# A change to a kernel

A Trainium2 kernel in Tile for eight cores. Each change is traced through the code before it is run; then its result is given, and at the end why.

## The reference

~~~python
import numpy as np
import jax
import jax.numpy as jnp
def _softmax(x, axis=-1):
    return jax.nn.softmax(x, axis=axis)
def _gelu(x):
    return jax.nn.gelu(x, approximate=True)
def _silu(x):
    return jax.nn.silu(x)
def _sigmoid(x):
    return jax.nn.sigmoid(x)
def _layernorm(x, axis=-1, eps=1e-05):
    m = jnp.mean(x, axis=axis, keepdims=True)
    v = jnp.var(x, axis=axis, keepdims=True)
    return (x - m) / jnp.sqrt(v + eps)
def _scatter_add(tgt, idx, src, axis=0):
    return tgt.at[idx].add(src)
def _segment_sum(src, seg, n):
    return jax.ops.segment_sum(src, seg, n)
kernel_name = 'mk_adj_resnorm_d2_adj_r2_b9aadf'
def setup_float32(seed: int=0):
    np.random.seed(seed)
    _w = jnp.asarray
    def _rec_inputs():
        import jax
        import jax.numpy as jnp
        _gk = jax.random.key(0)
        x = 7.22e-05 + 1 * jax.random.normal(jax.random.fold_in(_gk, 1), (16, 512, 256), jnp.float32)
        _a = jax.random.bernoulli(jax.random.fold_in(_gk, 2), 0.00390625, (16, 512, 512))
        _a = jnp.logical_or(_a, jnp.swapaxes(_a, -1, -2))
        _a = jnp.logical_or(_a, jnp.eye(512, dtype=bool))
        _af = _a.astype(jnp.float32)
        _af = _af * jax.random.uniform(jax.random.fold_in(_gk, 3), (16, 512, 512), jnp.float32, 0.05, 1)
        adj = _af
        return (x, adj)
    x, adj = _rec_inputs()
    def _L0_gnn_setup():
        import jax, jax.numpy as jnp
        import numpy as np
        key = jax.random.key(0)
        k1, k2, k3 = jax.random.split(key, 3)
        B, N, F, D = (8, 1024, 256, 256)
        x = jax.random.normal(k1, (B, N, F), dtype=jnp.float32)
        a = jax.random.uniform(k2, (B, N, N), dtype=jnp.float32)
        kernel = jax.random.normal(k3, (F, D), dtype=jnp.float32) * (1.0 / np.sqrt(F))
        return {'x': x, 'a': a, 'kernel': kernel}
    _L0_gnn_all = _L0_gnn_setup()
    _L0_gnn_in = {k: v for k, v in _L0_gnn_all.items() if k in ('kernel',)}
    del _L0_gnn_all
    def _L1_gnn_setup():
        import jax, jax.numpy as jnp
        import numpy as np
        B, N, D = (8, 1024, 256)
        key = jax.random.key(0)
        ks = jax.random.split(key, 8)
        scale = 0.5 / np.sqrt(D)
        x = jax.random.normal(ks[0], (B, N, D), dtype=jnp.float32)
        adj = jax.random.uniform(ks[1], (B, N, N), dtype=jnp.float32)
        Wq_w = jax.random.normal(ks[2], (D, D), dtype=jnp.float32) * scale
        Wk_w = jax.random.normal(ks[3], (D, D), dtype=jnp.float32) * scale
        Wv_w = jax.random.normal(ks[4], (D, D), dtype=jnp.float32) * scale
        Wq_b = jnp.zeros((D,), dtype=jnp.float32)
        Wk_b = jnp.zeros((D,), dtype=jnp.float32)
        Wv_b = jnp.zeros((D,), dtype=jnp.float32)
        return {'x': x, 'adj': adj, 'Wq_w': Wq_w, 'Wq_b': Wq_b, 'Wk_w': Wk_w, 'Wk_b': Wk_b, 'Wv_w': Wv_w, 'Wv_b': Wv_b}
    _L1_gnn_all = _L1_gnn_setup()
    _L1_gnn_in = {k: v for k, v in _L1_gnn_all.items() if k in ('Wq_w', 'Wq_b', 'Wk_w', 'Wk_b', 'Wv_w', 'Wv_b')}
    del _L1_gnn_all
    return {'x': x, 'adj': adj, 'L0_gnn_kernel': _L0_gnn_in['kernel'], 'L1_gnn_Wq_w': _L1_gnn_in['Wq_w'], 'L1_gnn_Wq_b': _L1_gnn_in['Wq_b'], 'L1_gnn_Wk_w': _L1_gnn_in['Wk_w'], 'L1_gnn_Wk_b': _L1_gnn_in['Wk_b'], 'L1_gnn_Wv_w': _L1_gnn_in['Wv_w'], 'L1_gnn_Wv_b': _L1_gnn_in['Wv_b']}
def reference_float32(x, adj, L0_gnn_kernel, L1_gnn_Wq_w, L1_gnn_Wq_b, L1_gnn_Wk_w, L1_gnn_Wk_b, L1_gnn_Wv_w, L1_gnn_Wv_b):
    import jax
    import jax.numpy as jnp
    def _L0_gnn_ref(x, a, kernel):
        import jax, jax.numpy as jnp
        import numpy as np
        t = jnp.einsum('bnm,bmf->bnf', a, x)
        out = jnp.einsum('bnf,fd->bnd', t, kernel)
        out = jax.nn.relu(out)
        mask = (jnp.sum((x != 0).astype(jnp.float32), axis=-1, keepdims=True) > 0).astype(jnp.float32)
        return out * mask
    def _L1_gnn_ref(x, adj, Wq_w, Wq_b, Wk_w, Wk_b, Wv_w, Wv_b):
        import jax, jax.numpy as jnp
        import numpy as np
        B, N, D = (8, 1024, 256)
        query = jnp.einsum('bnd,od->bno', x, Wq_w) + Wq_b
        keyt = jnp.einsum('bnd,od->bno', x, Wk_w) + Wk_b
        value = jnp.einsum('bnd,od->bno', x, Wv_w) + Wv_b
        weight = jnp.einsum('bqd,bkd->bqk', query, keyt)
        weight = adj * jnp.exp(weight)
        weight = weight / jnp.sum(weight, axis=2, keepdims=True)
        return jnp.einsum('bqk,bkd->bqd', weight, value)
    x = _layernorm(x + _L0_gnn_ref(x, adj, L0_gnn_kernel), axis=-1)
    x = _layernorm(x + _L1_gnn_ref(x, adj, L1_gnn_Wq_w, L1_gnn_Wq_b, L1_gnn_Wk_w, L1_gnn_Wk_b, L1_gnn_Wv_w, L1_gnn_Wv_b), axis=-1)
    return x
_drawn_inputs = setup_float32
def setup_float32(seed=0):
    import zlib
    import numpy as np
    out = dict(_drawn_inputs(seed))
    spreads = {'L1_gnn_Wq_b': (0.0, 0.1), 'L1_gnn_Wk_b': (0.0, 0.1), 'L1_gnn_Wv_b': (0.0, 0.1)}
    factors = {}
    for name, (base, spread) in spreads.items():
        noise = np.random.default_rng([zlib.crc32(name.encode()), seed]).standard_normal(out[name].shape)
        drawn = base * np.exp(spread * noise) if base else spread * noise
        out[name] = jnp.asarray(drawn.astype(out[name].dtype))
    for name, factor in factors.items():
        out[name] = (out[name] * factor).astype(out[name].dtype)
    return out
def setup_inputs():
    return {k: jnp.asarray(v).astype(jnp.bfloat16) for k, v in setup_float32(0).items()}
def reference(**inputs):
    out = reference_float32(**{k: v.astype(jnp.float32) for k, v in inputs.items()})
    return jax.tree.map(lambda v: v.astype(jnp.bfloat16), out)
~~~

## The kernel

This version passes the check below.

~~~python
import contextlib
import concourse.tile as tile
from concourse import mybir
from concourse.masks import make_identity
from concourse.replica_groups import get_cc_xor_peer_info
BF = mybir.dt.bfloat16
F32 = mybir.dt.float32
U16 = mybir.dt.uint16
ALU = mybir.AluOpType
ACTF = mybir.ActivationFunctionType
ET = mybir.EngineType
P = 128
EPS = 1e-5
BIG = 1.0e36
LINKS = [(1,), (4, 5), (2, 3, 6, 7)]
PAIR = [(1, 4, 5), (2, 3, 6, 7)]
ALL = [(1, 4, 5, 2, 3, 6, 7)]
PIECES = [
    (0, 0, 1, LINKS, True),
    (0, 1, 2, LINKS, True),
    (0, 2, 3, LINKS, False),
    (0, 3, 4, LINKS, True),
    (1, 0, 1, LINKS, False),
    (1, 1, 2, PAIR, True),
    (1, 2, 3, LINKS, False),
    (1, 3, 4, LINKS, True),
]
STORES = [
    (0, None), (0, 0), (1, None), (0, 1), (0, 2), (1, 0), (1, 1), (1, 2), (2, 0), (3, None), (2, 1),
    (2, 2), (3, 0), (3, 1), (3, 2), (5, None), (4, 0), (4, 1), (4, 2), (5, 0), (5, 1), (6, 0), (7, None),
    (6, 1), (6, 2), (7, 0), (7, 1), (7, 2),
]
def input_shard_spec():
    ax = ("core_b", "core_a", "hbm")
    return {"x": (ax, None, None), "adj": (ax, None, None)}
def shard_of(r):
    return 4 * ((r >> 1) & 1) + 2 * (r >> 2) + (r & 1)
VBIAS = ()
SCHEDULE = """
T00:P T00y:P T01:P T00e:V T01y:P T01e:A G00:P M0x:V M0y:V M0w:V M0z:V G01:P G00e:A M0:G H00:P G01e:A H00q:A T10:P
H00e:V T10y:P T11:P T10e:A T11y:P M1x:V H01:P H01q:A H00s0:V H00s1:V u:P T11e:A A1:P H00g0:V G10:P H01e:V H00l0:A
H00g1:V ue:V H01s2:V H00l1:A H00n:G Ae1:A G11:P H01s3:V H00k0:V H00k1:V H00r:A G10e:A H01g2:V H01n:V H00a0:G
H01g3:V M1y:V H01l2:A M1w:V H01l3:A H00a1:G H10:P M1z:V H01k2:V H01k3:G H01r:A H10q:A G11e:A A0:P H01a3:V M1:G
X00:P H10e:V X00y:P Ae0:A H01b3:G wvT:P X00e:A H11:P H01a2:V H00b1:G H11q:A H10s0:V wvTe:A X01:P X01y:P H10s1:V
Z00:P H01b2:G X01e:A H10g1:V H10g0:V H11e:V V00:P H10l0:A H10l1:A Z01:P Z00e:A H10n:V H11s2:V V01:P H11s3:V
H10k1:G H10k0:G H10r:A Z01e:A H11g2:V H10a0:G H11g3:V S000:P H00b0:V V01e:V H10a1:G H11l2:A S001:P H11l3:A H11n:V
S000e:A V00e:V X10:P H10b1:G S011:P S001e:A S000m:V X10y:P H11k3:G H11k2:V H11r:A S010:P S011e:A S001m:V H11a3:G
X10e:V Y00:P S010e:A H11a2:G Y00y:P S011m:V Z10:P Y00i:V S010m:G Y00e:V Y01:P Z10e:A Y01y:P Y00s:V X11:P V10:P
Y01i:V Y00g:V Y01e:V Y00l:A Y00n:G Y02:P Y00k:G Y00r:A Y02y:P Y01s:V V10e:A Y00a:G X11y:P S100:P Y02i:V Y01g:V
X11e:A Y02e:V send0:G Y03:P Y01l:A Y03y:P Y02s:V Y01n:G Y01k:V Y01r:A S101:P S100e:A H11b3:V Y01a:G Y02g:V Y03i:V
V11:P Y02l:A Y03e:V S101e:A send1:G Y02n:V S100m:V Z11:P Y02k:V Y02r:A V11e:A S101m:V Y02a:G Y10:P Y03s:V Z11e:A
Y10y:P H10b0:V send2:G Y11:P Y03g:V Y10i:V Y11y:P Y03l:A Y03n:G Y10e:V S110:P Y03k:G Y03r:A Y11i:V Y03a:G Y11e:V
S111:P S110e:A Y10s:V send3:G Y11s:V S111e:A Y10n:V H11b2:G Y10g:V S110m:V Y10l:A Y11g:V Y10k:V S111m:V Y12:P
Y10r:A Y11n:G Y11l:A Y10a:V Y12y:P Y11r:A send4:G Y13:P Y11k:V Y12i:V Y11a:A Y13y:P Y12e:V send5:G Y12s:V Y12n:V
Y12g:V Y13i:V Y12l:A Y13e:V Y12k:V Y12r:A Y12a:V Y13s:V send6:G Y13n:V Y13g:V Y13l:A Y13k:G Y13r:A Y13a:V send7:G
"""
def kernel(tc, ins, outs):
    nc = tc.nc
    out = outs[0]
    x, adj = ins["x"], ins["adj"]
    PE, ACT, DVE, POOL = ET.PE, ET.Activation, ET.DVE, ET.Pool
    with contextlib.ExitStack() as es:
        cst = es.enter_context(tc.tile_pool(name="cst", bufs=1))
        psp = es.enter_context(tc.psum_pool(name="psp", bufs=8))
        def sbt(shape, dt, name):
            return cst.tile(shape, dt, name=name)
        def bank(shape, dt):
            return psp.tile(shape, dt, name="bank", tag="bank")
        warm = sbt([P, 512], BF, "warm")
        nc.vector.memset(warm[:], 0.0)
        ident = sbt([P, P], BF, "ident")
        make_identity(nc, ident[:])
        epst = sbt([P, 1], F32, "epst")
        nc.vector.memset(epst[:], EPS)
        adjs = [sbt([P, 4, 512], BF, f"adj{b}") for b in range(2)]
        xs = [sbt([P, 4, 256], BF, f"x{b}") for b in range(2)]
        ker, wq, wk, wv = (sbt([P, 2, 256], BF, n) for n in ("ker", "wq", "wk", "wv"))
        bq = sbt([P, 2], BF, "bq")
        bvb = sbt([P, 256], BF, "bvb")
        def ldadj(eng, b, j, n):
            eng.dma_start(out=adjs[b][:, j:j + n, :], in_=adj[b].rearrange("(p j) m -> p j m", j=4)[:, j:j + n, :])
        def ldx(eng, b):
            eng.dma_start(out=xs[b][:], in_=x[b].rearrange("(p j) f -> p j f", j=4))
        def ldw(eng, t, w):
            eng.dma_start(out=t[:], in_=w[:, :].rearrange("(o p) d -> p o d", p=P))
        with tc.manual_schedule(engines={ET.SP, ET.Activation}):
            nc.scalar.preload_act_table_set("natural_log_exp_and_others")
            for j in range(4):
                ldadj(nc.scalar if j % 2 else nc.sync, 0, j, 1)
            ldx(nc.sync, 0)
            ldw(nc.scalar, ker, ins["L0_gnn_kernel"])
            ldadj(nc.sync, 1, 0, 2)
            ldadj(nc.sync, 1, 2, 2)
            ldx(nc.sync, 1)
            ldw(nc.sync, wq, ins["L1_gnn_Wq_w"])
            ldw(nc.sync, wk, ins["L1_gnn_Wk_w"])
            ldw(nc.sync, wv, ins["L1_gnn_Wv_w"])
        nc.gpsimd.dma_start(out=bq[:], in_=ins["L1_gnn_Wq_b"][:].rearrange("(o p) -> p o", p=P))
        nc.gpsimd.dma_start(out=bvb[:], in_=ins["L1_gnn_Wv_b"][:].rearrange("(o d) -> o d", o=1).to_broadcast((P, 256)))
        recv = [sbt([P, 8, (j1 - j0) * 256], BF, f"recv{k}") for k, (b, j0, j1, *_) in enumerate(PIECES)]
        rows = {(b, j): recv[k][:, 0, (j - j0) * 256:(j - j0 + 1) * 256] for k, (b, j0, j1, *_) in enumerate(PIECES) for j in range(j0, j1)}
        lanes = [(k, n) for k, piece in enumerate(PIECES) for n in range(len(piece[3]))]
        A = sbt([P, 2, 256], BF, "A")
        u = sbt([P, 2], F32, "u")
        wvT = sbt([P, 2, 256], BF, "wvT")
        B = {}
        ops = {}
        pst = {}
        def batch_tiles(b):
            for n, sh, dt in (
                ("adjT", [P, 4, 512], BF), ("tT", [P, 2, 512], BF), ("h", [P, 4, 256], BF), ("x1", [P, 4, 256], BF),
                ("x1b", [P, 4, 256], BF), ("x1T", [P, 2, 512], BF), ("zT", [P, 2, 512], BF), ("V", [P, 4, 258], BF),
                ("E", [P, 4, 512], BF), ("PT", [P, 4, 512], BF), ("r", [P, 4, 256], BF),
                ("xa", [P, 4, P], U16), ("xnz", [P, 4], F32), ("zrow", [P, 4], F32), ("ri", [P, 4], F32), ("nm1", [P, 4], F32), ("nb1", [P, 4], F32), ("nb2", [P, 4], F32), ("nm2", [P, 4], F32),
                ("bs1", [P, 4, 6], F32), ("mv1", [P, 4, 2], F32), ("rs1", [P, 4], F32),
                ("bs2", [P, 4, 6], F32), ("mv2", [P, 4, 2], F32), ("rs2", [P, 4], F32),
            ):
                B[n, b] = sbt(sh, dt, f"{n}_{b}")
            nc.gpsimd.memset(B["V", b][:, :, 256:258], 1.0)
        for b in range(2):
            batch_tiles(b)
        def copy(e, dst, src):
            if e == "A":
                nc.scalar.copy(dst, src)
            else:
                nc.vector.tensor_copy(dst, src)
        def op(name):
            def put(fn):
                ops[name] = fn
            return put
        def weights():
            for dt in range(2):
                @op(f"A{dt}")
                def _(e, dt=dt):
                    ps = pst["A", dt] = bank([P, 512], F32)
                    for o in range(2):
                        nc.tensor.matmul(ps[:, :256], lhsT=wq[:, o, dt * P:(dt + 1) * P], rhs=wk[:, o, :], start=(o == 0), stop=(o == 1))
                @op(f"Ae{dt}")
                def _(e, dt=dt):
                    copy(e, A[:, dt, :], pst["A", dt][:, :256])
            @op("u")
            def _(e):
                ps = pst["u"] = bank([P, 512], F32)
                for dt in range(2):
                    for o in range(2):
                        nc.tensor.matmul(ps[:, dt:dt + 1], lhsT=wk[:, o, dt * P:(dt + 1) * P], rhs=bq[:, o:o + 1], start=(o == 0), stop=(o == 1))
            @op("ue")
            def _(e):
                copy(e, u[:], pst["u"][:, :2])
            @op("wvT")
            def _(e):
                ps = pst["wvT"] = bank([P, 2, 256], BF)
                for dt in range(2):
                    for o in range(2):
                        nc.tensor.transpose(ps[:, dt, o * P:(o + 1) * P], wv[:, o, dt * P:(dt + 1) * P], ident[:])
            @op("wvTe")
            def _(e):
                copy(e, wvT[:], pst["wvT"][:])
        def apply(e, dst, src, mv, nm, nb, rs):
            if e == "A":
                nc.scalar.activation(dst, src, ACTF.Identity, bias=nb, scale=rs)
            elif e == "G":
                nc.gpsimd.tensor_scalar(out=dst, in0=src, scalar1=nm, scalar2=rs, op0=ALU.add, op1=ALU.mult)
            else:
                nc.vector.tensor_scalar(out=dst, in0=src, scalar1=mv[:, 0:1], scalar2=rs, op0=ALU.subtract, op1=ALU.mult)
        def front(b):
            g = lambda n: B[n, b]
            av = adjs[b][:].rearrange("p j (m i) -> p j m i", i=4)
            xa = g("xa")
            @op(f"M{b}x")
            def _(e):
                xw = xs[b][:].bitcast(U16)
                nc.vector.tensor_tensor(out=xa[:], in0=xw[:, :, :P], in1=xw[:, :, P:], op=ALU.bitwise_or)
            @op(f"M{b}y")
            def _(e):
                nc.vector.tensor_tensor(out=xa[:, :, :64], in0=xa[:, :, :64], in1=xa[:, :, 64:], op=ALU.bitwise_or)
            @op(f"M{b}w")
            def _(e):
                nc.vector.tensor_scalar(out=xa[:, :, :64], in0=xa[:, :, :64], scalar1=0x7FFF, scalar2=None, op0=ALU.bitwise_and)
            @op(f"M{b}z")
            def _(e):
                nc.vector.tensor_reduce(out=g("xnz")[:], in_=xa[:, :, :64], axis=mybir.AxisListType.X, op=ALU.max)
            @op(f"M{b}")
            def _(e):
                eng = nc.gpsimd if e == "G" else nc.vector
                eng.tensor_scalar(out=g("zrow")[:], in0=g("xnz")[:], scalar1=0.0, scalar2=BIG, op0=ALU.is_equal, op1=ALU.mult)
                eng.tensor_scalar(out=g("zrow")[:], in0=g("zrow")[:], scalar1=EPS, scalar2=None, op0=ALU.add)
            for jp in range(2):
                sl, js = slice(jp * 256, (jp + 1) * 256), slice(2 * jp, 2 * jp + 2)
                for jj in range(2):
                    @op(f"T{b}{jp}" + "y" * jj)
                    def _(e, jp=jp, jj=jj):
                        if jj == 0:
                            pst["T", b, jp] = bank([P, 4, 256], BF)
                        for i in range(4):
                            nc.tensor.transpose(pst["T", b, jp][:, i, jj * P:(jj + 1) * P], av[:, 2 * jp + jj, :, i], ident[:])
                @op(f"T{b}{jp}e")
                def _(e, jp=jp, sl=sl):
                    copy(e, g("adjT")[:, :, sl], pst["T", b, jp][:])
                @op(f"G{b}{jp}")
                def _(e, jp=jp, sl=sl):
                    ps = pst["G", b, jp] = bank([P, 2, 256], F32)
                    for f in range(2):
                        for i in range(4):
                            nc.tensor.matmul(ps[:, f, :], lhsT=xs[b][:, i, f * P:(f + 1) * P], rhs=g("adjT")[:, i, sl], start=(i == 0), stop=(i == 3))
                @op(f"G{b}{jp}e")
                def _(e, jp=jp, sl=sl):
                    copy(e, g("tT")[:, :, sl], pst["G", b, jp][:])
                @op(f"H{b}{jp}")
                def _(e, jp=jp):
                    ps = pst["H", b, jp] = bank([P, 2, 256], F32)
                    for jj in range(2):
                        j = 2 * jp + jj
                        for f in range(2):
                            nc.tensor.matmul(ps[:, jj, :], lhsT=g("tT")[:, f, j * P:(j + 1) * P], rhs=ker[:, f, :], start=(f == 0), stop=(f == 1))
                @op(f"H{b}{jp}q")
                def _(e, jp=jp, js=js):
                    if f"H{b}{jp}e:G" in order:
                        nc.scalar.activation(g("h")[:, js, :], pst["H", b, jp][:], ACTF.Relu)
                @op(f"H{b}{jp}e")
                def _(e, jp=jp, js=js):
                    if e == "G":
                        nc.gpsimd.tensor_tensor(out=g("h")[:, js, :], in0=g("h")[:, js, :], in1=xs[b][:, js, :], op=ALU.add)
                    else:
                        nc.vector.scalar_tensor_tensor(out=g("h")[:, js, :], in0=pst["H", b, jp][:], scalar=0.0, in1=xs[b][:, js, :], op0=ALU.max, op1=ALU.add)
                for j in (2 * jp, 2 * jp + 1):
                    @op(f"H{b}{jp}l{j}")
                    def _(e, j=j):
                        nc.scalar.activation(g("rs1")[:, j:j + 1], g("mv1")[:, j, 1:2], ACTF.Ln, bias=g("zrow")[:, j:j + 1])
                @op(f"H{b}{jp}r")
                def _(e, js=js):
                    nc.scalar.activation(g("rs1")[:, js], g("rs1")[:, js], ACTF.Exp, scale=-0.5)
                @op(f"H{b}{jp}n")
                def _(e, jp=jp, js=js):
                    if any(f"H{b}{jp}a{j}:{x}" in order for x in "AG" for j in (2 * jp, 2 * jp + 1)):
                        (nc.gpsimd if e == "G" else nc.vector).tensor_scalar(out=g("nm1")[:, js], in0=g("mv1")[:, js, 0], scalar1=-1.0, scalar2=None, op0=ALU.mult)
                for j in (2 * jp, 2 * jp + 1):
                    @op(f"H{b}{jp}s{j}")
                    def _(e, j=j):
                        nc.vector.bn_stats(out=g("bs1")[:, j, :], in_=g("h")[:, j, :])
                    @op(f"H{b}{jp}g{j}")
                    def _(e, j=j):
                        nc.vector.bn_aggr(out=g("mv1")[:, j, :], in_=g("bs1")[:, j, :])
                    @op(f"H{b}{jp}k{j}")
                    def _(e, jp=jp, j=j):
                        if f"H{b}{jp}a{j}:A" in order:
                            (nc.gpsimd if e == "G" else nc.vector).tensor_tensor(out=g("nb1")[:, j:j + 1], in0=g("nm1")[:, j:j + 1], in1=g("rs1")[:, j:j + 1], op=ALU.mult)
                    @op(f"H{b}{jp}a{j}")
                    def _(e, j=j):
                        apply(e, g("x1")[:, j, :], g("h")[:, j, :], g("mv1")[:, j, :], g("nm1")[:, j:j + 1], g("nb1")[:, j:j + 1], g("rs1")[:, j:j + 1])
                    @op(f"H{b}{jp}b{j}")
                    def _(e, j=j):
                        eng = nc.gpsimd if e == "G" else nc.vector
                        eng.tensor_tensor(out=g("x1b")[:, j, :], in0=g("x1")[:, j, :], in1=bvb[:], op=ALU.add)
                for jj in range(2):
                    @op(f"X{b}{jp}" + "y" * jj)
                    def _(e, jp=jp, jj=jj):
                        if jj == 0:
                            pst["X", b, jp] = bank([P, 2, 256], BF)
                        for d in range(2):
                            nc.tensor.transpose(pst["X", b, jp][:, d, jj * P:(jj + 1) * P], g("x1")[:, 2 * jp + jj, d * P:(d + 1) * P], ident[:])
                @op(f"X{b}{jp}e")
                def _(e, jp=jp, sl=sl):
                    copy(e, g("x1T")[:, :, sl], pst["X", b, jp][:])
        def back(b):
            g = lambda n: B[n, b]
            for jp in range(2):
                sl, js = slice(jp * 256, (jp + 1) * 256), slice(2 * jp, 2 * jp + 2)
                @op(f"V{b}{jp}")
                def _(e, jp=jp):
                    ps = pst["V", b, jp] = bank([P, 2, 256], F32)
                    for ii in range(2):
                        i = 2 * jp + ii
                        for d in range(2):
                            nc.tensor.matmul(ps[:, ii, :], lhsT=g("x1T")[:, d, i * P:(i + 1) * P], rhs=wvT[:, d, :], start=(d == 0), stop=(d == 1))
                @op(f"V{b}{jp}e")
                def _(e, jp=jp, js=js):
                    if b in VBIAS:
                        nc.vector.tensor_tensor(out=g("V")[:, js, :256], in0=pst["V", b, jp][:], in1=bvb[:, None, :].to_broadcast((P, 2, 256)), op=ALU.add)
                    else:
                        copy(e, g("V")[:, js, :256], pst["V", b, jp][:])
                @op(f"Z{b}{jp}")
                def _(e, jp=jp, sl=sl):
                    ps = pst["Z", b, jp] = bank([P, 2, 256], F32)
                    for d2 in range(2):
                        for d in range(2):
                            nc.tensor.matmul(ps[:, d2, :], lhsT=A[:, d, d2 * P:(d2 + 1) * P], rhs=g("x1T")[:, d, sl], start=(d == 0), stop=(d == 1))
                @op(f"Z{b}{jp}e")
                def _(e, jp=jp, sl=sl):
                    for d2 in range(2):
                        dst, src = g("zT")[:, d2, sl], pst["Z", b, jp][:, d2, :]
                        if e == "A":
                            nc.scalar.activation(dst, src, ACTF.Identity, bias=u[:, d2:d2 + 1])
                        else:
                            nc.vector.tensor_scalar(out=dst, in0=src, scalar1=u[:, d2:d2 + 1], scalar2=None, op0=ALU.add)
                for ip in range(2):
                    ii = slice(2 * ip, 2 * ip + 2)
                    @op(f"S{b}{jp}{ip}")
                    def _(e, jp=jp, ip=ip, sl=sl):
                        ps = pst["S", b, jp, ip] = bank([P, 2, 256], F32)
                        for k in range(2):
                            i = 2 * ip + k
                            for d in range(2):
                                nc.tensor.matmul(ps[:, k, :], lhsT=g("x1T")[:, d, i * P:(i + 1) * P], rhs=g("zT")[:, d, sl], start=(d == 0), stop=(d == 1))
                    @op(f"S{b}{jp}{ip}e")
                    def _(e, jp=jp, ip=ip, ii=ii, sl=sl):
                        nc.scalar.activation(g("E")[:, ii, sl], pst["S", b, jp, ip][:], ACTF.Exp)
                    @op(f"S{b}{jp}{ip}m")
                    def _(e, ii=ii, sl=sl):
                        eng = nc.gpsimd if e == "G" else nc.vector
                        eng.tensor_tensor(out=g("PT")[:, ii, sl], in0=g("E")[:, ii, sl], in1=g("adjT")[:, ii, sl], op=ALU.mult)
            for j in range(4):
                c = slice(j, j + 1)
                for ip in range(2):
                    @op(f"Y{b}{j}" + "y" * ip)
                    def _(e, j=j, ip=ip):
                        if ip == 0:
                            pst["Y", b, j] = bank([P, 512], F32)
                        for i in (2 * ip, 2 * ip + 1):
                            nc.tensor.matmul(pst["Y", b, j][:, :257], lhsT=g("PT")[:, i, j * P:(j + 1) * P], rhs=g("V")[:, i, :257], start=(i == 0), stop=(i == 3))
                @op(f"Y{b}{j}i")
                def _(e, j=j, c=c):
                    nc.vector.reciprocal(g("ri")[:, c], pst["Y", b, j][:, 256:257])
                @op(f"Y{b}{j}e")
                def _(e, j=j, c=c):
                    nc.vector.scalar_tensor_tensor(out=g("r")[:, j, :], in0=pst["Y", b, j][:, :256], scalar=g("ri")[:, c], in1=g("x1" if b in VBIAS else "x1b")[:, j, :], op0=ALU.mult, op1=ALU.add)
                @op(f"Y{b}{j}s")
                def _(e, j=j):
                    nc.vector.bn_stats(out=g("bs2")[:, j, :], in_=g("r")[:, j, :])
                @op(f"Y{b}{j}g")
                def _(e, j=j):
                    nc.vector.bn_aggr(out=g("mv2")[:, j, :], in_=g("bs2")[:, j, :])
                @op(f"Y{b}{j}n")
                def _(e, j=j, c=c):
                    if f"Y{b}{j}a:V" not in order:
                        (nc.gpsimd if e == "G" else nc.vector).tensor_scalar(out=g("nm2")[:, c], in0=g("mv2")[:, j, 0:1], scalar1=-1.0, scalar2=None, op0=ALU.mult)
                @op(f"Y{b}{j}l")
                def _(e, j=j, c=c):
                    nc.scalar.activation(g("rs2")[:, c], g("mv2")[:, j, 1:2], ACTF.Ln, bias=epst[:])
                @op(f"Y{b}{j}r")
                def _(e, c=c):
                    nc.scalar.activation(g("rs2")[:, c], g("rs2")[:, c], ACTF.Exp, scale=-0.5)
                @op(f"Y{b}{j}k")
                def _(e, j=j, c=c):
                    if f"Y{b}{j}a:A" in order:
                        (nc.gpsimd if e == "G" else nc.vector).tensor_tensor(out=g("nb2")[:, c], in0=g("nm2")[:, c], in1=g("rs2")[:, c], op=ALU.mult)
                @op(f"Y{b}{j}a")
                def _(e, j=j, c=c):
                    apply(e, rows[b, j], g("r")[:, j, :], g("mv2")[:, j, :], g("nm2")[:, c], g("nb2")[:, c], g("rs2")[:, c])
        ov = out[:, :, :].rearrange("(r b) (p j) d -> b p r (j d)", b=2, j=4)
        def send(cc, k):
            groups = PIECES[k][3]
            for arm in tc.SwitchCoreId([ET.Pool], n=128):
                r = arm.logical % 8
                if r == 0:
                    if k == 0:
                        cc.wait_entry_barrier(synchronizes=[t[:, 1:, :] for t in recv])
                else:
                    n = next(n for n, ranks in enumerate(groups) if r in ranks)
                    peer = get_cc_xor_peer_info(arm.logical, r)
                    cc.remote_dma(recv[k][:, shard_of(r), :], recv[k][:, 0, :], remote_sem=cc.sems[lanes.index((k, n))], pid=peer.peer_pid, routing_id=peer.peer_routing_id, dma_engine_mask=peer.peer_dma_mask, local_sem=cc.sems[-1])
        def store(cc):
            for arm in tc.SwitchCoreId([ET.Pool, ET.SP], n=128):
                r = arm.logical % 8
                if r == 0:
                    for k, n in STORES:
                        b, j0, j1, groups, apart = PIECES[k]
                        s0, s1 = 0, 1
                        if n is not None:
                            ranks = groups[n]
                            s0, s1 = shard_of(ranks[0]), shard_of(ranks[-1]) + 1
                            tot = sum(bin(get_cc_xor_peer_info(arm.logical ^ q, q).peer_dma_mask).count("1") for q in ranks)
                            cc.wait_inc(cc.sems[lanes.index((k, n))], tot, acquire=[recv[k][:, s0:s1, :]])
                            s0 = 0 if n == 0 and not apart else s0
                        nc.sync.dma_start(out=ov[b][:, s0:s1, j0 * 256:j1 * 256], in_=recv[k][:, s0:s1, :])
                else:
                    peer = get_cc_xor_peer_info(arm.logical, r)
                    done = len(PIECES) * bin(peer.peer_dma_mask).count("1")
                    cc.wait_inc(cc.sems[-1], done, acquire_for_writing=[t[:, 0, :] for t in recv], block_collective=True)
        order = SCHEDULE.split()
        weights()
        for b in range(2):
            front(b)
            back(b)
        with tc.collective(replica_groups=[list(range(8))], shared_outs=[t[:, 1:, :] for t in recv], sems=len(lanes) + 1) as cc:
            for k in range(len(PIECES)):
                ops[f"send{k}"] = lambda e, k=k: send(cc, k)
            with tc.manual_schedule(engines={PE, ACT, DVE, POOL}):
                ps = bank([P, 512], F32)
                for _ in range(4):
                    nc.tensor.matmul(ps[:], lhsT=warm[:, :P], rhs=warm[:], start=True, stop=True)
                for entry in order:
                    name, e = entry.split(":")
                    ops[name](e)
                store(cc)
        nc.sync.keepalive_nop([nc.sync.lower_ap(t[:]) for t in recv])
~~~

## The check

Each version is built for the chip and then run in the instruction-level simulator with its race detector on. The run must end, and the outputs must be finite and agree with the reference within bounds. A version can fail by a data race, a semaphore race, a deadlock, NaN or inf, wrong values, a read of memory that it has not written, or a refusal by the build. The simulator fills memory that was never written with NaN and refuses most reads of bytes that still belong to an earlier tile. Tile gives a tile its slot at its first write; tiles of one tag take their slots in the order in which the code first writes them, while other ready work may be reordered; a deadlock over slots is found when the kernel is built.

## Change 1, to the kernel above

~~~diff
--- before.py
+++ after.py
@@ -22,13 +22,13 @@
     (0, 3, 4, LINKS, True),
     (1, 0, 1, LINKS, False),
     (1, 1, 2, PAIR, True),
-    (1, 2, 3, LINKS, False),
+    (1, 2, 3, PAIR, True),
     (1, 3, 4, LINKS, True),
 ]
 STORES = [
-    (0, None), (0, 0), (1, None), (0, 1), (0, 2), (1, 0), (1, 1), (1, 2), (2, 0), (3, None), (2, 1),
-    (2, 2), (3, 0), (3, 1), (3, 2), (5, None), (4, 0), (4, 1), (4, 2), (5, 0), (5, 1), (6, 0), (7, None),
-    (6, 1), (6, 2), (7, 0), (7, 1), (7, 2),
+    (0, None), (0, 0), (1, None), (0, 1), (0, 2), (1, 0), (1, 1), (1, 2), (2, 0), (2, 1), (3, None),
+    (2, 2), (3, 0), (3, 1), (3, 2), (5, None), (4, 0), (4, 1), (4, 2), (5, 0), (6, None), (5, 1),
+    (7, None), (6, 0), (6, 1), (7, 0), (7, 1), (7, 2),
 ]
 def input_shard_spec():
     ax = ("core_b", "core_a", "hbm")
@@ -37,22 +37,23 @@
     return 4 * ((r >> 1) & 1) + 2 * (r >> 2) + (r & 1)
 VBIAS = ()
 SCHEDULE = """
-T00:P T00y:P T01:P T00e:V T01y:P T01e:A G00:P M0x:V M0y:V M0w:V M0z:V G01:P G00e:A M0:G H00:P G01e:A H00q:A T10:P
-H00e:V T10y:P T11:P T10e:A T11y:P M1x:V H01:P H01q:A H00s0:V H00s1:V u:P T11e:A A1:P H00g0:V G10:P H01e:V H00l0:A
-H00g1:V ue:V H01s2:V H00l1:A H00n:G Ae1:A G11:P H01s3:V H00k0:V H00k1:V H00r:A G10e:A H01g2:V H01n:V H00a0:G
-H01g3:V M1y:V H01l2:A M1w:V H01l3:A H00a1:G H10:P M1z:V H01k2:V H01k3:G H01r:A H10q:A G11e:A A0:P H01a3:V M1:G
-X00:P H10e:V X00y:P Ae0:A H01b3:G wvT:P X00e:A H11:P H01a2:V H00b1:G H11q:A H10s0:V wvTe:A X01:P X01y:P H10s1:V
-Z00:P H01b2:G X01e:A H10g1:V H10g0:V H11e:V V00:P H10l0:A H10l1:A Z01:P Z00e:A H10n:V H11s2:V V01:P H11s3:V
-H10k1:G H10k0:G H10r:A Z01e:A H11g2:V H10a0:G H11g3:V S000:P H00b0:V V01e:V H10a1:G H11l2:A S001:P H11l3:A H11n:V
-S000e:A V00e:V X10:P H10b1:G S011:P S001e:A S000m:V X10y:P H11k3:G H11k2:V H11r:A S010:P S011e:A S001m:V H11a3:G
-X10e:V Y00:P S010e:A H11a2:G Y00y:P S011m:V Z10:P Y00i:V S010m:G Y00e:V Y01:P Z10e:A Y01y:P Y00s:V X11:P V10:P
-Y01i:V Y00g:V Y01e:V Y00l:A Y00n:G Y02:P Y00k:G Y00r:A Y02y:P Y01s:V V10e:A Y00a:G X11y:P S100:P Y02i:V Y01g:V
-X11e:A Y02e:V send0:G Y03:P Y01l:A Y03y:P Y02s:V Y01n:G Y01k:V Y01r:A S101:P S100e:A H11b3:V Y01a:G Y02g:V Y03i:V
-V11:P Y02l:A Y03e:V S101e:A send1:G Y02n:V S100m:V Z11:P Y02k:V Y02r:A V11e:A S101m:V Y02a:G Y10:P Y03s:V Z11e:A
-Y10y:P H10b0:V send2:G Y11:P Y03g:V Y10i:V Y11y:P Y03l:A Y03n:G Y10e:V S110:P Y03k:G Y03r:A Y11i:V Y03a:G Y11e:V
-S111:P S110e:A Y10s:V send3:G Y11s:V S111e:A Y10n:V H11b2:G Y10g:V S110m:V Y10l:A Y11g:V Y10k:V S111m:V Y12:P
-Y10r:A Y11n:G Y11l:A Y10a:V Y12y:P Y11r:A send4:G Y13:P Y11k:V Y12i:V Y11a:A Y13y:P Y12e:V send5:G Y12s:V Y12n:V
-Y12g:V Y13i:V Y12l:A Y13e:V Y12k:V Y12r:A Y12a:V Y13s:V send6:G Y13n:V Y13g:V Y13l:A Y13k:G Y13r:A Y13a:V send7:G
+T00:P T00y:P T01:P T00e:V T01y:P T01e:A G00:P M0x:V M0y:V M0w:V M0z:V G01:P G00e:A M0:G T10:P G01e:V T10y:P H00:P
+T10e:A H00q:A T11:P H00e:V T11y:P H01:P H01q:A T11e:A G10:P H00s0:V H00s1:V H01e:V u:P A0:P G10e:A H00g1:V G11:P
+H00g0:V H01s2:V H00n:G H00l1:A H01s3:V H00l0:A Ae0:A H01g2:V H00k0:G H00k1:G ue:V H01g3:V H00r:A M1x:V H10:P
+H01l3:A H00a1:G H00a0:V H01l2:A H10q:A G11e:A A1:P M1y:V H01n:G H10e:V X00:P H01k3:V H01k2:G X00y:P H01r:A wvT:P
+Ae1:A H01a3:G H11:P X00e:A H01a2:V M1w:V H11q:A H10s1:V H01b2:G wvTe:A X01:P X01y:P M1z:V Z00:P X01e:A H10s0:V
+M1:G V00:P H10g1:V Z00e:A H11e:V Z01:P H10g0:V H10l1:A H11s3:V H10n:G S000:P H10l0:A H01b3:G Z01e:V H10k0:G
+H10k1:G H10r:A V00e:A S001:P H10a0:G S000e:A H11g3:V V01:P H11s2:V H10a1:G H00b0:V S001e:A S011:P H11g2:V S000m:V
+V01e:A H10b1:G S001m:V X10:P X10y:P Y00:P H11l3:A H11n:V H10b0:V H00b1:G H11l2:A Y00y:P X10e:V H11k3:V H11k2:V
+S010:P H11r:A S011e:A Y00i:V H11a2:G Y00e:V Z10:P S010e:A H11a3:G Y00s:V Y01:P Z10e:A Y01y:P S011m:G S010m:V
+X11:P Y00g:V X11y:P Y01i:V V10:P Y00n:V Y00l:A Y01e:V Y00k:V Y00r:A Y02:P H11b2:V X11e:A Y00a:G Y01s:V Y02y:P
+V10e:A S100:P H11b3:V Y01g:V send0:G Y02i:V Y01l:A Y02e:V S101:P Y01k:V Y01n:G Y01r:A S100e:A Y02s:V Y03:P Y01a:G
+Y03y:P S101e:A Y02g:V S100m:V V11:P send1:G Y02l:A Y03i:V S101m:V Z11:P Y02k:G Y02n:G Y02r:A V11e:A Y03e:V Y02a:G
+Y10:P Z11e:A Y03s:V Y10y:P send2:G Y11:P Y03g:V Y10i:V Y11y:P Y03n:V Y03l:A Y10e:V S110:P Y03k:V Y03r:A Y11i:V
+Y10s:V Y03a:G S111:P S110e:A Y11e:V Y10n:V send3:G Y10g:V S111e:A Y11s:V S110m:V Y10l:A Y11n:G Y11g:V Y10k:G
+S111m:V Y10r:A Y12:P Y11l:A Y10a:V Y11k:G Y12y:P Y11r:A Y11a:V send4:G Y13:P Y12i:V Y13y:P send5:G Y12e:V Y12s:V
+Y13i:V Y12n:V Y12g:V Y13e:V Y12l:A Y12k:G Y12r:A Y13s:V Y12a:V Y13n:G Y13g:V send6:G Y13l:A Y13k:G Y13r:A Y13a:V
+send7:G
 """
 def kernel(tc, ins, outs):
     nc = tc.nc
~~~

### Trace

1. The diff, in order.
 - `PIECES[6]`: `LINKS, False` becomes `PAIR, True`. This touches `lanes`, the `cc.sems` count, the groups in `send` and `store`, and shards of `recv[6]`, whose shape [P, 8, 256] does not change.
 - `STORES`: adds `(6, None)`, drops `(6, 2)`, swaps `(2, 1)` with `(3, None)`, and reorders the entries around pieces 5 to 7.
 - `SCHEDULE`: every row is reordered. Engine moves include G01e A to V, V00e V to A, Z01e A to V, H00a0 G to V, H01a3 V to G, H10n V to G, S011m V to G, S010m G to V, and several b, n and k entries. It touches the "bank" slots and the order of traced reads and writes.

2. Semaphore lanes. The old count was 7 pieces of 3 plus one of 2, giving 23 lanes. The new count is 6·3 + 2·2 = 22, so `sems=len(lanes) + 1` is 23. Lanes (6,0) and (6,1) have indices 17 and 18; (7,0) to (7,2) take 19 to 21. `cc.sems[-1]` is 22, a separate one. Every `lanes.index((k, n))` in STORES must exist: (6,2) would not, and it is gone. The lookup closes.

3. Could the wait on lane (6,0) be met by the wrong increments? Ranks 1, 4 and 5 each send once, `next(n ...)` gives n=0 for all three, and `tot` sums mask bits over exactly those three. There is one wait, at the full total, so a partial arrival cannot satisfy it. Lane (6,1) sums ranks 2, 3, 6 and 7 in the same way. Local completion: `done = len(PIECES) * ...` still counts 8 sends per core. This closes on the sum.

4. Shard ranges. `shard_of`: 1→1, 4→2, 5→3, 2→4, 3→5, 6→6, 7→7. Group 0 of PAIR gives s0=1, s1=4; group 1 gives s0=4, s1=8. Both ranges are contiguous and match their senders. With `apart` True, `s0 = 0 if n == 0 and not apart else s0` leaves s0 at 1, so shard 0 must come from `(6, None)`, which is present. Every output shard of piece 6 is then stored once.

5. Is any store lost elsewhere? Pieces 0, 1, 3 and 7 have None, 0, 1, 2; pieces 2 and 4 have 0, 1, 2 with shard 0 folded into n=0; pieces 5 and 6 have None, 0, 1. That is 16 + 6 + 6 = 28 entries, which matches the new list. Nothing is missing or doubled.

6. Can the SP queue on core 0 stall for ever? `(6, None)` reads shard 0 written by Y12a, which is local. The other cores' sends depend on their own rows and not on core 0's stores. `store(cc)` is traced after send7, so no Pool wait precedes a send that it needs. No cycle appears.

7. Producers in batch 0, walked through the new order.
 - T00e and T01e precede G00 and G01; G00e precedes H00, which reads only tT columns 0 to 255; G01e:V precedes H01.
 - H00s0 and s1 follow H00e; g1 and g0 precede H00n:G; l1 and l0 follow M0 and precede H00r; H00a1:G and H00a0:V follow. H00a0 takes `mv[:, 0:1]`, already aggregated.
 - H01g2 and g3, then l3 and l2, H01n:G, H01r, H01a3:G, H01a2:V, X01.
 - Ae0 and Ae1 precede Z00; ue precedes Z00e; wvTe precedes V00.
 - X00e precedes Z00 and V00; X01e precedes Z01, V01 and S001.
 - Z00e precedes S000 and S001; Z01e precedes S011 and S010.
 Each read has its writer before it.

8. Attention and residual, batch 0. Y00 needs S000m and V00e, and Y00y needs S001m and V01e; all four stand before. Y02 reads PT half jp=1, written by S011m:G and S010m:V, both before `Y02:P`. x1b: H00b0 before Y00e, H00b1 before Y01e, H01b2 and b3 before Y02e and Y03e. Y00n:V, Y01n:G, Y02n:G and Y03n:V each follow their g and precede their a:G, so nm2 is written.

9. Batch 1. M1x, y, w, z and M1 come in order before H10l1. H10n:G follows g1 and g0; H11n:V follows g3 and g2; both precede their G applies. X10e precedes Z10, V10 and S100; X11e precedes S101, Z11 and V11. V11e precedes Y10y; S110m and S111m precede Y12. H11b2 and b3 come before Y12e and Y13e.

10. Suspicion: Y10n:V stands before Y10g:V, and Y12n:V before Y12g:V. Would they read unwritten mv2? The op runs only `if f"Y{b}{j}a:V" not in order`; Y10a, Y11a, Y12a and Y13a are all :V, so the four are empty. Likewise all k entries are empty, since no `a` has :A, and H..q is empty since no `e` has :G. The conditions close it.

11. Each send against its rows: Y00a, send0; Y01a, send1; Y02a, send2; Y03a, send3; Y10a, send4; Y11a, send5; Y12a, send6; Y13a, send7. All hold.

12. PSUM slots, live banks in list order. At T11: H00, T11. After A0: G10, u, A0 = 3. At G11: u, A0, G11 = 3. At H11: A1 freed by Ae1, X00, wvT, H11 = 3. At Z00: H11, X01, Z00 = 3. At S000: V00, Z01, S000 = 3. At Y00: S011, X10, Y00 = 3. At Y02: X11, V10, Y02 = 3. At S111: Y11, S110, S111 = 3. Last: Y12, Y13 = 2. The peak is 3 of 8, so no slot waits on a later entry.

13. Bank contents. Groups inside one tile run one after another, so a later `start` clears bits of finished groups only; the Trainium skill (PSUM page) says that clearing leaves data. Y00 and Y00y accumulate in a bank of their own, with only other banks' work between. Y00i follows Y00y, and two live tiles never share a bank.

14. Operands of moved ops. Z01e on V is `tensor_scalar` from fp32 PSUM with the fp32 [P,1] scalar `u`, out to SBUF bf16: legal. V00e on A is a plain copy. S011m, H01a3, H01n and H10n on Pool read SBUF only; the PSUM page bars GpSimd from PSUM, and none of them names it.

15. Forecast. No tile grows, and the queue order has no forward read. The riskiest new access is the merged lane of piece 6 with three or four senders; it is closed by `tot` summing over `ranks` and by shard ranges 1:4 and 4:8. Next is Y02's read of PT, closed by both m entries standing earlier. The version should pass.

Verdict before the run: it passes the check (chance of passing: 93 in 100).

### Result

The version passed the check.

## Why change 1 passed

A near version gave wrong values:

~~~text
AssertionError: relative error 5.067758e-02 > 2e-2
assert 0.05067758103174641 < 0.02
~~~

From that version to this one (the hunks that bear on the fault; one other is left out):

~~~diff
--- before.py
+++ after.py
@@ -38,20 +38,21 @@
 VBIAS = ()
 SCHEDULE = """
-T00:P T00y:P T01:P T00e:V T01y:P T01e:A G00:P M0x:V M0y:V M0w:V M0z:V G01:P G00e:A M0:G H00:P G01e:A H00q:A T10:P
-H00e:V T10y:P T11:P T10e:A T11y:P M1x:V H01:P H01q:A H00s0:V H00s1:V u:P T11e:A A1:P H00g0:V G10:P H01e:V H00l0:A
-H00g1:V ue:V H01s2:V H00l1:A H00n:G Ae1:A G11:P H01s3:V H00k0:V H00k1:V H00r:A G10e:A H01g2:V H01n:V H00a0:G
-H01g3:V M1y:V H01l2:A M1w:V H01l3:A H00a1:G H10:P M1z:V H01k2:V H01k3:G H01r:A H10q:A G11e:A A0:P H01a3:V M1:G
-X00:P H10e:G X00y:P Ae0:A H01b3:G wvT:P X00e:A H11:P H01a2:V H00b1:G H11q:A H10s0:V wvTe:A X01:P X01y:P H10s1:V
-Z00:P H01b2:G X01e:A H10g1:V H10g0:V H11e:V V00:P H10l0:A H10l1:A Z01:P Z00e:A H10n:V H11s2:V V01:P H11s3:V
-H10k1:G H10k0:G H10r:A Z01e:A H11g2:V H10a0:G H11g3:V S000:P H00b0:V V01e:V H10a1:G H11l2:A S001:P H11l3:A H11n:V
-S000e:A V00e:V X10:P H10b1:G S011:P S001e:A S000m:V X10y:P H11k3:G H11k2:V H11r:A S010:P S011e:A S001m:V H11a3:G
-X10e:V Y00:P S010e:A H11a2:A Y00y:P S011m:V Z10:P Y00i:V S010m:G Y00e:V Y01:P Z10e:A Y01y:P Y00s:V X11:P V10:P
-Y01i:V Y00g:V Y01e:V Y00l:A Y00n:G Y02:P Y00k:G Y00r:A Y02y:P Y01s:V V10e:A Y00a:G X11y:P S100:P Y02i:V Y01g:V
-X11e:A Y02e:V send0:G Y03:P Y01l:A Y03y:P Y02s:V Y01n:G Y01k:V Y01r:A S101:P S100e:A H11b3:V Y01a:G Y02g:V Y03i:V
-V11:P Y02l:A Y03e:V S101e:A send1:G Y02n:V S100m:V Z11:P Y02k:V Y02r:A V11e:A S101m:V Y02a:A Y10:P Y03s:V Z11e:A
-Y10y:P H10b0:V send2:G Y11:P Y03g:V Y10i:V Y11y:P Y03l:A Y03n:G Y10e:V S110:P Y03k:G Y03r:A Y11i:V Y03a:G Y11e:V
-S111:P S110e:A Y10s:V send3:G Y11s:V S111e:A Y10n:V H11b2:G Y10g:V S110m:V Y10l:A Y11g:V Y10k:V S111m:V Y12:P
-Y10r:A Y11n:G Y11l:A Y10a:V Y12y:P Y11r:A send4:G Y13:P Y11k:V Y12i:V Y11a:A Y13y:P Y12e:V send5:G Y12s:V Y12n:V
-Y12g:V Y13i:V Y12l:A Y13e:V Y12k:V Y12r:A Y12a:V Y13s:V send6:G Y13n:V Y13g:V Y13l:A Y13k:G Y13r:A Y13a:V send7:G
+T00:P T00y:P T01:P T00e:V T01y:P T01e:A G00:P M0x:V M0y:V M0w:V M0z:V G01:P G00e:A M0:G T10:P G01e:V T10y:P H00:P
+T10e:A H00q:A T11:P H00e:V T11y:P H01:P H01q:A T11e:A G10:P H00s0:V H00s1:V H01e:V u:P A0:P G10e:A H00g1:V G11:P
+H00g0:V H01s2:V H00n:G H00l1:A H01s3:V H00l0:A Ae0:A H01g2:V H00k0:G H00k1:G ue:V H01g3:V H00r:A M1x:V H10:P
+H01l3:A H00a1:G H00a0:V H01l2:A H10q:A G11e:A A1:P M1y:V H01n:G H10e:V X00:P H01k3:V H01k2:G X00y:P H01r:A wvT:P
+Ae1:A H01a3:G H11:P X00e:A H01a2:V M1w:V H11q:A H10s1:V H01b2:G wvTe:A X01:P X01y:P M1z:V Z00:P X01e:A H10s0:V
+M1:G V00:P H10g1:V Z00e:A H11e:V Z01:P H10g0:V H10l1:A H11s3:V H10n:G S000:P H10l0:A H01b3:G Z01e:V H10k0:G
+H10k1:G H10r:A V00e:A S001:P H10a0:G S000e:A H11g3:V V01:P H11s2:V H10a1:G H00b0:V S001e:A S011:P H11g2:V S000m:V
+V01e:A H10b1:G S001m:V X10:P X10y:P Y00:P H11l3:A H11n:V H10b0:V H00b1:G H11l2:A Y00y:P X10e:V H11k3:V H11k2:V
+S010:P H11r:A S011e:A Y00i:V H11a2:G Y00e:V Z10:P S010e:A H11a3:G Y00s:V Y01:P Z10e:A Y01y:P S011m:G S010m:V
+X11:P Y00g:V X11y:P Y01i:V V10:P Y00n:V Y00l:A Y01e:V Y00k:V Y00r:A Y02:P H11b2:V X11e:A Y00a:G Y01s:V Y02y:P
+V10e:A S100:P H11b3:V Y01g:V send0:G Y02i:V Y01l:A Y02e:V S101:P Y01k:V Y01n:G Y01r:A S100e:A Y02s:V Y03:P Y01a:G
+Y03y:P S101e:A Y02g:V S100m:V V11:P send1:G Y02l:A Y03i:V S101m:V Z11:P Y02k:G Y02n:G Y02r:A V11e:A Y03e:V Y02a:G
+Y10:P Z11e:A Y03s:V Y10y:P send2:G Y11:P Y03g:V Y10i:V Y11y:P Y03n:V Y03l:A Y10e:V S110:P Y03k:V Y03r:A Y11i:V
+Y10s:V Y03a:G S111:P S110e:A Y11e:V Y10n:V send3:G Y10g:V S111e:A Y11s:V S110m:V Y10l:A Y11n:G Y11g:V Y10k:G
+S111m:V Y10r:A Y12:P Y11l:A Y10a:V Y11k:G Y12y:P Y11r:A Y11a:V send4:G Y13:P Y12i:V Y13y:P send5:G Y12e:V Y12s:V
+Y13i:V Y12n:V Y12g:V Y13e:V Y12l:A Y12k:G Y12r:A Y13s:V Y12a:V Y13n:G Y13g:V send6:G Y13l:A Y13k:G Y13r:A Y13a:V
+send7:G
 """
 def kernel(tc, ins, outs):
~~~

The place that could most easily break is the reordering of `SCHEDULE`: the text of `order` decides what some entries compute. For an `:A` apply, `apply` takes `bias=nb, scale=rs`. The matching k entry then writes `nb1` or `nb2` as `nm * rs`, under `if f"H{b}{jp}a{j}:A" in order` or its `Y` twin. That product is right only if k follows the r entry, which turns `Ln` into `Exp(-0.5 * ...)`.

The near version has `H11a2:A` and `Y02a:A`, with `H11k2:V H11r:A` and `Y02k:V Y02r:A`. Both k entries come alive one step early, so the bias is -mean·ln(var + eps) instead of -mean·rstd. Everything stays ordered and finite, hence only `relative error 5.067758e-02 > 2e-2`. The message does not divide the error between the two applies, each of which covers 128 rows. `H10e:G` is sound: `H10q:A` writes Relu first.

The passing version has `H11a2:G` and `Y02a:G`; `apply` then uses `nm` and the finished `rs`, so the k entries are empty although they still stand before r. Before the change, `Y11a:A` was safe because `Y11r:A` preceded `Y11k:V`. The rule comes from the code.

On a chip. No chip run of this version is shown, and a pass in the simulator leaves that open.

The trace in hindsight. The forecast was right. Step 10 decided it: "all k entries are empty, since no `a` has :A" is true of the new order, and it is what separates this version from the near one. Steps 7 to 9 add that the `nm` values exist before the Pool applies; step 9 is the one that covers `H11a2:G`.

Recounted: 22 lanes with 23 semaphores, 28 stores, shard ranges 1:4 and 4:8, and a peak of three live banks all agree with the code. The pass settles the doubt about the merged lane of piece 6 for this check only.

To carry over. When a schedule edit changes the engine of an apply, check which conditional helper entries it switches on, and that each of those stands after the entry finishing its operand: here k after r, not merely after l.
